# A change to a kernel

A Trainium2 kernel in raw Bass. Each change is traced through the code before it is run; then its result is given, and at the end why.

## The reference

~~~python
import numpy as np
import jax
import jax.numpy as jnp
def _softmax(x, axis=-1):
    return jax.nn.softmax(x, axis=axis)
def _gelu(x):
    return jax.nn.gelu(x, approximate=True)
def _silu(x):
    return jax.nn.silu(x)
def _sigmoid(x):
    return jax.nn.sigmoid(x)
def _layernorm(x, axis=-1, eps=1e-05):
    m = jnp.mean(x, axis=axis, keepdims=True)
    v = jnp.var(x, axis=axis, keepdims=True)
    return (x - m) / jnp.sqrt(v + eps)
def _scatter_add(tgt, idx, src, axis=0):
    return tgt.at[idx].add(src)
def _segment_sum(src, seg, n):
    return jax.ops.segment_sum(src, seg, n)
kernel_name = 'mk_decoder_preln_d1_seqx_r4_526f86'
def setup_inputs(seed: int=0):
    np.random.seed(seed)
    _w = jnp.asarray
    def _rec_inputs():
        import jax
        import jax.numpy as jnp
        _rk = jax.random.key(seed)
        x = 7.22e-05 + 1 * jax.random.normal(jax.random.fold_in(_rk, 1), (4, 512, 512), jnp.float32)
        _lenS = 512 - jax.random.randint(jax.random.fold_in(_rk, 7), (4,), 0, max(1, 512 // 4) + 1, jnp.int32)
        _lenS2 = 512 - jax.random.randint(jax.random.fold_in(_rk, 8), (4,), 0, max(1, 512 // 4) + 1, jnp.int32)
        _ctx_2048P = jax.random.normal(jax.random.fold_in(_rk, 11), (4, 16, 512), jnp.float32)
        _ctx_2048c = jax.random.dirichlet(jax.random.fold_in(_rk, 511), 0.3 * jnp.ones((16,), jnp.float32), (4, 512))
        _ctx_2048t = jnp.einsum('bsk,bkd->bsd', _ctx_2048c, _ctx_2048P)
        _ctx_2048t = _ctx_2048t * jax.lax.rsqrt(jnp.mean(jnp.square(_ctx_2048t)) + 1e-12) * 0.953939
        ctx_2048 = 4.13588e-05 + 0.999923 * (_ctx_2048t + 0.3 * jax.random.normal(jax.random.fold_in(_rk, 611), (4, 512, 512), jnp.float32))
        return (x, ctx_2048)
    x, ctx_2048 = _rec_inputs()
    def _L0_attn_setup():
        import jax, jax.numpy as jnp
        import numpy as np
        B, S, D = (2, 512, 512)
        H, G = (32, 8)
        GS = H // G
        HD = D // H
        key = jax.random.key(seed)
        ks = jax.random.split(key, 5)
        x = jax.random.normal(ks[0], (B, S, D), dtype=jnp.float32)
        Wq = jax.random.normal(ks[1], (D, D), dtype=jnp.float32) * 0.02
        Wk = jax.random.normal(ks[2], (G * HD, D), dtype=jnp.float32) * 0.02
        Wv = jax.random.normal(ks[3], (G * HD, D), dtype=jnp.float32) * 0.02
        Wo = jax.random.normal(ks[4], (D, D), dtype=jnp.float32) * 0.02
        return {'x': x, 'Wq': Wq, 'Wk': Wk, 'Wv': Wv, 'Wo': Wo}
    _L0_attn_all = _L0_attn_setup()
    _L0_attn_in = {k: v for k, v in _L0_attn_all.items() if k in ('Wq', 'Wk', 'Wv', 'Wo')}
    del _L0_attn_all
    def _L0_xattn_setup():
        import jax, jax.numpy as jnp
        import numpy as np
        N_HEAD = 8
        key = jax.random.key(seed)
        k1, k2, k3 = jax.random.split(key, 3)
        b, d, m = (4, 256, 512)
        c, n = (256, 512)
        q = jax.random.normal(k1, (b, d, m), dtype=jnp.float32)
        k = jax.random.normal(k2, (d // d * b, d, n), dtype=jnp.float32).reshape(b, d, n)
        v = jax.random.normal(k3, (b, c, n), dtype=jnp.float32)
        return {'q': q, 'k': k, 'v': v}
    _L0_xattn_all = _L0_xattn_setup()
    _L0_xattn_in = {k: v for k, v in _L0_xattn_all.items() if k in ()}
    del _L0_xattn_all
    def _L0_ffn_setup():
        import jax, jax.numpy as jnp
        import numpy as np
        EPS = 1e-05
        def _quant_weight(w):
            scale = jnp.mean(jnp.abs(w)) + EPS
            wq = jnp.clip(jnp.round(w / scale), -1.0, 1.0)
            return (wq, scale)
        def _quant_act(x):
            s = jnp.max(jnp.abs(x), axis=-1, keepdims=True) / 127.0 + EPS
            xq = jnp.clip(jnp.round(x / s), -128.0, 127.0)
            return (xq, s)
        def _qlinear(x, w):
            wq, ws = _quant_weight(w)
            xq, xs = _quant_act(x)
            y = jnp.einsum('bsi,oi->bso', xq, wq)
            return y * xs * ws
        key = jax.random.key(seed)
        k1, k2, k3, k4 = jax.random.split(key, 4)
        H, I = (512, 2048)
        x = jax.random.normal(k1, (4, 1024, H), dtype=jnp.float32)
        w_gate = jax.random.normal(k2, (I, H), dtype=jnp.float32) * (1.0 / np.sqrt(H))
        w_up = jax.random.normal(k3, (I, H), dtype=jnp.float32) * (1.0 / np.sqrt(H))
        w_down = jax.random.normal(k4, (H, I), dtype=jnp.float32) * (1.0 / np.sqrt(I))
        return {'x': x, 'w_gate': w_gate, 'w_up': w_up, 'w_down': w_down}
    _L0_ffn_all = _L0_ffn_setup()
    _L0_ffn_in = {k: v for k, v in _L0_ffn_all.items() if k in ('w_gate', 'w_up', 'w_down')}
    del _L0_ffn_all
    return {'x': x, 'ctx_2048': ctx_2048, 'L0_attn_Wq': _L0_attn_in['Wq'], 'L0_attn_Wk': _L0_attn_in['Wk'], 'L0_attn_Wv': _L0_attn_in['Wv'], 'L0_attn_Wo': _L0_attn_in['Wo'], 'L0_ffn_w_gate': _L0_ffn_in['w_gate'], 'L0_ffn_w_up': _L0_ffn_in['w_up'], 'L0_ffn_w_down': _L0_ffn_in['w_down']}
def reference(x, ctx_2048, L0_attn_Wq, L0_attn_Wk, L0_attn_Wv, L0_attn_Wo, L0_ffn_w_gate, L0_ffn_w_up, L0_ffn_w_down):
    import jax
    import jax.numpy as jnp
    def _L0_attn_ref(x, Wq, Wk, Wv, Wo):
        import jax, jax.numpy as jnp
        import numpy as np
        B, S, D = (2, 512, 512)
        H, G = (32, 8)
        GS = H // G
        HD = D // H
        b, s, _ = x.shape
        q = (x @ Wq.T).reshape(b, s, G, GS, HD)
        k = (x @ Wk.T).reshape(b, s, G, HD)
        v = (x @ Wv.T).reshape(b, s, G, HD)
        scores = jnp.einsum('bqgjd,bkgd->bgjqk', q, k) / np.sqrt(HD).astype(np.float32)
        qpos = jnp.arange(s)
        mask = qpos[:, None] < qpos[None, :]
        scores = jnp.where(mask, -jnp.inf, scores)
        w = jax.nn.softmax(scores, axis=-1)
        ctx = jnp.einsum('bgjqk,bkgd->bqgjd', w, v).reshape(b, s, D)
        return ctx @ Wo.T
    def _L0_xattn_ref(q, k, v):
        import jax, jax.numpy as jnp
        import numpy as np
        N_HEAD = 8
        b, d, m = q.shape
        c = v.shape[1]
        h = N_HEAD
        qh = q.reshape(b * h, d // h, m)
        kh = k.reshape(b * h, d // h, -1)
        vh = v.reshape(b * h, c // h, -1)
        scale = 1.0 / jnp.sqrt(jnp.asarray(d // h, dtype=q.dtype))
        qk = jnp.einsum('bdm,bdn->bmn', qh, kh) * scale
        sm = jax.nn.softmax(qk, axis=-1)
        ret = jnp.einsum('bmn,bcn->bcm', sm, vh)
        return ret.reshape(b, c, m)
    def _L0_ffn_ref(x, w_gate, w_up, w_down):
        import jax, jax.numpy as jnp
        import numpy as np
        EPS = 1e-05
        def _quant_weight(w):
            scale = jnp.mean(jnp.abs(w)) + EPS
            wq = jnp.clip(jnp.round(w / scale), -1.0, 1.0)
            return (wq, scale)
        def _quant_act(x):
            s = jnp.max(jnp.abs(x), axis=-1, keepdims=True) / 127.0 + EPS
            xq = jnp.clip(jnp.round(x / s), -128.0, 127.0)
            return (xq, s)
        def _qlinear(x, w):
            wq, ws = _quant_weight(w)
            xq, xs = _quant_act(x)
            y = jnp.einsum('bsi,oi->bso', xq, wq)
            return y * xs * ws
        gate = jax.nn.silu(_qlinear(x, w_gate))
        up = _qlinear(x, w_up)
        return _qlinear(gate * up, w_down)
    x = x + _L0_attn_ref(_layernorm(x, axis=-1), L0_attn_Wq, L0_attn_Wk, L0_attn_Wv, L0_attn_Wo)
    x = x + _L0_xattn_ref(_layernorm(x, axis=-1), ctx_2048, ctx_2048)
    x = x + _L0_ffn_ref(_layernorm(x, axis=-1), L0_ffn_w_gate, L0_ffn_w_up, L0_ffn_w_down)
    return x
_drawn_inputs = setup_inputs
def setup_inputs(seed=0):
    import zlib
    import numpy as np
    out = dict(_drawn_inputs(seed))
    spreads = {}
    factors = {'L0_attn_Wq': 8.0, 'L0_attn_Wk': 7.743}
    for name, (base, spread) in spreads.items():
        noise = np.random.default_rng([zlib.crc32(name.encode()), seed]).standard_normal(out[name].shape)
        drawn = base * np.exp(spread * noise) if base else spread * noise
        out[name] = jnp.asarray(drawn.astype(out[name].dtype))
    for name, factor in factors.items():
        out[name] = (out[name] * factor).astype(out[name].dtype)
    return out
~~~

## The kernel

This version passes the check below. Parts that the changes do not touch are left out, as marked.

~~~python
import numpy as np
import concourse.bass as bass
from concourse import mybir
from contextlib import ExitStack
F32 = mybir.dt.float32
F32R = mybir.dt.float32r
BF16 = mybir.dt.bfloat16
ALU = mybir.AluOpType
ACT = mybir.ActivationFunctionType
AX = mybir.AxisListType
P = 128
BATCH, SEQ, DIM = 4, 512, 512
TOKENS = BATCH * SEQ
TILES = TOKENS // P
TPB = SEQ // P
KD = DIM // P
HEADS, GROUPS, HDIM = 32, 8, 16
GSZ = HEADS // GROUPS
XHEADS, XROWS = 8, 64
FF = 2048
KF = FF // P
# ... lines 22 to 24 left out
NEG = -1e30
LOWEST = -3e38
STACK = 96
# ... lines 28 to 39 left out
class Store:
    def __init__(self, nc, ctx, phase, sems_ctx):
        self.nc, self.ctx, self.phase, self.sems_ctx = nc, ctx, phase, sems_ctx
    def sb(self, name, shape, dt=F32):
        return self.ctx.enter_context(self.nc.sbuf_tensor(f"{self.phase}_{name}", shape, dt))
    def ps(self, name, shape, dt=F32):
        return self.ctx.enter_context(self.nc.psum_tensor(f"{self.phase}_{name}", shape, dt))
    def sem(self, name):
        return self.sems_ctx.enter_context(self.nc.semaphore(f"{self.phase}_{name}"))
    def sems(self, name, n=UNROLL):
        return [self.sem(f"{name}{k}") for k in range(n)]
class Steps:
    COUNT = BATCH * GROUPS
    LAST = COUNT + 5
    BLOCKS = GSZ * TPB
    STACK_LOADS = 6
    HEADROWS = GSZ * HDIM
    OUT, TURN = "out", "turn"
    EARLY_STEPS, EARLY_BANKS, BANKS = 2, 2, 4
    def __init__(self):
        units = []
        for j in range(0, GSZ, 2):
# ... lines 62 to 65 left out
        for i in range(self.LAST):
# ... lines 67 to 70 left out
    def bank(self, keep, i, k):
# ... lines 72 to 81 left out
def first_scores(nc, pe, st, keep, i, k):
# ... lines 83 to 88 left out
    for j, qt, c in st.units[k]:
        w = (qt + 1) * P
        last = nc.tensor.matmul(st.bank(keep, i, k)[:, c:c + w], keep["qs"][0:STACK, s, j, qt * P:(qt + 1) * P], keep["ks"][0:STACK, s, 0:w],
                                start=True, stop=True)
    last.then_inc(keep["p1_full"], 1)
def turn_maxima(nc, pe, st, keep, i):
    if 0 <= i - 1 < st.COUNT:
        pe.wait_ge(keep["p1_used"], st.use[i - 1, st.nu - 1] + 1)
        bank_free(pe, st, keep, i, st.TURN)
        nc.tensor.transpose(st.bank(keep, i, st.TURN)[0:st.BLOCKS, 0:P], keep["mx"][:, (i - 1) % 2, :], keep["ident"][:]).then_inc(keep["p1_full"], 1)
def keep_maxima(nc, dve, st, keep, i, k, junk):
    bank = st.bank(keep, i, k)
    slots = junk.shape[1] // 2
    dve.wait_ge(keep["p1_full"], st.use[i, k] + 1)
    for n, (j, qt, c) in enumerate(st.units[k]):
        w, col = (qt + 1) * P, TPB * j + qt
        dve.sem_inc(keep["dve_passed"], 1)
        best = nc.vector.tensor_tensor_reduce(out=junk[:, 2 * (st.use[i, k] % slots) + n, 0:w], in0=bank[:, c:c + w],
# ... lines 107 to 109 left out
def split_maxima(nc, dve, st, keep, i):
    j = i - 1
    maxima = st.bank(keep, i, st.TURN)[0:st.BLOCKS, 0:P]
# ... lines 113 to 120 left out
def load_stacks(sp, st, scr, keep, i):
    b, g, s = i // GROUPS, i % GROUPS, i % UNROLL
    qs, ks = keep["qs"], keep["ks"]
# ... lines 124 to 129 left out
    for qpart, count in ((0, 3), (1, 2), (2, 1)):
        rows = slice(first * HDIM, (first + count) * HDIM)
        src = scr["qp"][qpart, bass.ds(DIM * b + st.HEADROWS * g, st.HEADROWS), :].rearrange("(r j) c -> r (j c)", r=HDIM)
        sp.dma_start(qs[rows, s, :, :].rearrange("p j c -> p (j c)"),
                     src.unsqueeze(1).broadcast_to([HDIM, count, GSZ * SEQ])).then_inc(keep["stacks_in"][s], 16)
# ... lines 135 to 137 left out
def load_maxima(sp, st, keep, j):
    sp.wait_ge(keep["p1_used"], st.use[j + 1, st.TURN] + 1)
    for part in range(2):
        sp.dma_start(keep["qs"][STACK + part:STACK + part + 1, j % UNROLL, :, :].rearrange("p j c -> p (j c)"),
                     keep["mrow"][:, j % UNROLL, part, :]).then_inc(keep["m_in"][j % UNROLL], 16)
def place_attention(nc, ctx, keep, st):
# ... lines 144 to 146 left out
        keep[name] = ctx.enter_context(nc.sbuf_tensor(f"b_{name}", shape, dt))
    for name in ("wg", "tok"):
        at[name] = keep["at"][name]
    here("probs", [P, 2, GSZ * sum(SEQ - kb * P for kb in range(TPB))])
# ... lines 151 to 170 left out
    bank = {n: ctx.enter_context(nc.psum_tensor(f"ab_{n}", [P, SEQ], F32)) for n in ("e0", "e1", "t0", "t1", "j0", "j1", "j2", "pv")}
    keep["p1_early"] = [bank["e0"], bank["e1"]]
    keep["p1"] = [bank["t0"], bank["t1"], bank["e1"], bank["e0"]]
    keep["a_tr"], keep["a_pj"], keep["pv"] = [bank["t0"], bank["t1"]], [bank["j0"], bank["j1"], bank["j2"]], bank["pv"]
    keep["p2"] = [bank["j2"], bank["j0"], bank["j1"]]
def attention(nc, io, scr, keep):
    st = Steps()
    with ExitStack() as ctx:
# ... lines 179 to 183 left out
        def _(sp):
# ... lines 185 to 187 left out
        def _(pool):
# ... lines 189 to 191 left out
        def _(act):
# ... lines 193 to 195 left out
        def _(dve):
# ... lines 197 to 199 left out
        def _(pe):
            projections["tensor"](pe)
            heads["tensor"](pe)
def project_qkv(nc, ctx, io, scr, keep, st):
# ... lines 204 to 210 left out
    PJ = 3
# ... lines 212 to 214 left out
    veps = m.sb("veps", [P, TPB]); veps_done = m.sem("veps_done")
# ... lines 216 to 223 left out
    x0_in, w_in = m.sems("x0_in", TPB), {t: m.sem(f"w_in_{t}") for t in ("wk", "wq", "wv")}
    wof_in = m.sem("wof_in")
    consts, ident_z = m.sem("consts"), m.sem("ident_z")
    ones_set = m.sem("ones_set")
    w_high = m.sem("w_high")
    w_split = m.sem("w_split")
    x_in, stat_done, aggr_done, rstd_done, normed = (m.sem(s) for s in ("x_in", "stat", "aggr", "rstd", "normed"))
    transposed, hi_done, lo_done = m.sem("transposed"), m.sem("hi_done"), m.sem("lo_done")
    projected, part_h, rest_done, part_m, part_l = (m.sem(s) for s in ("projected", "part_h", "rest_done", "part_m", "part_l"))
    parts_out = keep["parts_out"]
    v_projected, v_read, v_turned, v_kept = m.sem("v_projected"), m.sem("v_read"), m.sem("v_turned"), m.sem("v_kept")
    wst_in = m.sems("wst_in", 3)
    abs_done, total, scaled = m.sem("abs_done"), m.sem("total"), m.sem("scaled")
    wo_high, padded = m.sem("wo_high"), m.sem("padded")
# ... lines 238 to 296 left out
    def gpsimd(pool):
        nc.gpsimd.memset(keep["minus_half"][:], -0.5)
        nc.gpsimd.memset(keep["ident"][:], 0.0)
        nc.gpsimd.memset(keep["identb"][:], 0.0)
        nc.gpsimd.memset(keep["mask_qk"][:], 0.0)
        nc.gpsimd.memset(keep["mask_kq"][:], 0.0).then_inc(ident_z, 1)
        pool.wait_ge(ident_z, 1)
        for name in ("ident", "identb"):
            nc.gpsimd.affine_select(out=keep[name][:], in_=keep[name][:], compare_op=ALU.not_equal, fill=1.0,
                                    base=0, pattern=[[-1, P]], channel_multiplier=1)
        nc.gpsimd.affine_select(out=keep["mask_qk"][:, SEQ - P:], in_=keep["mask_qk"][:, SEQ - P:],
                                compare_op=ALU.is_ge, fill=NEG, base=0, pattern=[[-1, P]], channel_multiplier=1)
        nc.gpsimd.affine_select(out=keep["mask_kq"][:], in_=keep["mask_kq"][:], compare_op=ALU.is_ge, fill=NEG,
                                base=0, pattern=[[0, GSZ], [1, P]], channel_multiplier=-1).then_inc(consts, 1)
# ... lines 311 to 335 left out
        nc.gpsimd.memset(keep["ks"][STACK:P, :, :], 1.0).then_inc(padded, 1)
# ... lines 337 to 496 left out
    def tensor(pe):
        def rouse(n):
            for _ in range(n):
                nc.tensor.matmul(pj[0][:, 0:P], ones[:], ones[:], start=True, stop=True)
        pe.wait_ge(ones_set, 1)
        rouse(12)
        pe.wait_ge(consts, 1)
        def turn(b, t):
# ... lines 505 to 507 left out
            for k in range(KD):
                last = nc.tensor.transpose(turned(b, t)[:, k, :], xn[:, t, k * P:(k + 1) * P], keep["ident"][:])
            last.then_inc(transposed, 1)
        def turn_v(b):
            pe.wait_ge(v_read, b + 1)
            for t in range(TPB):
                last = nc.tensor.transpose(pv[:, t, :], vts[:, t * P:(t + 1) * P], keep["ident"][:])
            last.then_inc(v_turned, 1)
        def tile(b, idx):
# ... lines 517 to 519 left out
            if t == V_TILE:
                if b > 0:
                    pe.wait_ge(v_kept, b)
                bank = pv.rearrange("p t c -> p (t c)")
            else:
                g = NT * b + PARTED.index(t)
                if g >= PJ:
                    pe.wait_ge(rest_done, g - PJ + 1)
                bank = pj[g % PJ][:]
            n = 0
            for k in range(KD):
                for wp, xp in ((whi, xhi), (whi, xlo), (wlo, xhi)):
                    last = nc.tensor.matmul(bank, wp[:, k, columns(t)], xp[:, b % 2, k, :], start=n == 0, stop=n == 3 * KD - 1)
                    n += 1
            last.then_inc(v_projected if t == V_TILE else projected, 1)
        def early(b, idx):
            for i, k in early_after(b, idx):
                if k == st.TURN:
                    turn_maxima(nc, pe, st, keep, i)
                else:
                    first_scores(nc, pe, st, keep, i, k)
        for t in range(TPB):
            turn(0, t)
            if t == 1:
                rouse(2)
        rouse(4)
        for b in range(BATCH):
            more = b + 1 < BATCH
            pe.wait_ge(lo_done, TPB * (b + 1))
            tile(b, 0)
            early(b, 0)
            tile(b, 1)
            early(b, 1)
            tile(b, 2)
            early(b, 2)
            if more:
                turn(b + 1, 0)
                turn(b + 1, 1)
            tile(b, 3)
            early(b, 3)
            if more:
                turn(b + 1, 2)
                turn(b + 1, 3)
            tile(b, 4)
            early(b, 4)
            turn_v(b)
            if not more:
                pe.wait_ge(abs_done, 3 * BATCH)
                nc.tensor.matmul(tr[0][:, 0, 0:3 * BATCH], ones[:], asum[:].rearrange("p w b -> p (w b)"), start=True,
                                 stop=True).then_inc(total, 1)
            tile(b, 5)
            early(b, 5)
    keep.update(padded=padded, rest_done=rest_done, part_l=part_l, lo_done=lo_done, scaled=scaled, v_kept=v_kept)
    return {"sync": sync, "gpsimd": gpsimd, "scalar": scalar, "vector": vector, "tensor": tensor}
def self_attention(nc, ctx, io, scr, keep, st):
    STEPS, LAST = st.COUNT, st.LAST
    BANKS2 = 3
    OUT, TURN = st.OUT, st.TURN
    HEADROWS = st.HEADROWS
    m = Store(nc, ctx, "b", keep["semaphores"])
    qs, ks, mx = keep["qs"], keep["ks"], keep["mx"]
    width = [SEQ - kb * P for kb in range(TPB)]
    at = [GSZ * sum(width[:kb]) for kb in range(TPB)]
    probs, junk, osb, wst = (keep[n] for n in ("probs", "junk", "osb", "wst"))
    rec = m.sb("rec", [P, 2, TPB, GSZ])
    tok = keep["tok"]
    CH, PART = 2048, 512
    p2, pv = keep["p2"], keep["pv"]
    p1_full, p1_used, m_in = keep["p1_full"], keep["p1_used"], keep["m_in"]
    scores, exps = m.sem("scores"), m.sem("exps")
    weighted, osb_full = m.sem("weighted"), m.sem("osb_full")
    rec_done = m.sem("rec_done")
    wst_in, wq1, wq2 = m.sems("wst_in", 2), m.sem("wq1"), m.sem("wq2")
    EXPS = []
    for kb in range(TPB):
        EXPS.append((kb, 0, GSZ, 0, P))
        rest = width[kb] - P
        if rest:
            EXPS += [(kb, j, SEQ // rest, P, rest) for j in range(0, GSZ, SEQ // rest)]
    EXPS_OF = [sum(e[0] <= kb for e in EXPS) for kb in range(TPB)]
    NE = len(EXPS)
    def pblock(s, kb):
        return probs[:, s, at[kb]:at[kb] + GSZ * width[kb]].rearrange("p (j w) -> p j w", j=GSZ)
    def sync(sp):
        for i in range(st.EARLY_STEPS, LAST):
            if UNROLL <= i < STEPS:
                sp.wait_ge(scores, NE * (i - UNROLL + 1))
                load_stacks(sp, st, scr, keep, i)
            j = i - 2
            if 0 < j < STEPS:
                load_maxima(sp, st, keep, j)
    def gpsimd(pool):
        weights = (("w_gate", keep["wg"]), ("w_up", keep["wu"]), ("w_down", keep["wd"]))
        LOADS = KD * FF // CH
        PARTS = CH // PART
        def load(c):
            w, name = c // LOADS, weights[c // LOADS][0]
            if due(PARTS * (c - 1)):
                pool.wait_ge(wq2, PARTS * (c - 1))
            pool.dma_start(wst[:, c % 2, :], io[name][:, bass.ds(CH * (c % LOADS), CH)]).then_inc(wst_in[c % 2], 16)
        def quantise(t):
            c, part = divmod(t, PARTS)
            if part == 0:
                if c + 1 < 3 * LOADS:
                    load(c + 1)
                pool.wait_ge(wst_in[c % 2], 16 * (c // 2 + 1))
            w = c // LOADS
            raw = wst[:, c % 2, PART * part:PART * (part + 1)]
            start = CH * (c % LOADS) + PART * part
            out = weights[w][1][:].rearrange("p k n -> p (k n)")[:, start:start + PART]
            nc.gpsimd.tensor_scalar(raw, raw, keep["winv"][:, w:w + 1], MAGIC, ALU.mult, ALU.add).then_inc(wq1, 1)
            pool.wait_ge(wq1, t + 1)
            nc.gpsimd.tensor_scalar(out, raw, MAGIC, None, ALU.subtract).then_inc(wq2, 1)
            pool.wait_ge(wq2, t + 1)
            nc.gpsimd.tensor_scalar(out, out, 1.0, -1.0, ALU.min, ALU.max)
        NPARTS = BATCH * (DIM // P + 1)
        pool.wait_ge(keep["rest_done"], NPARTS)
        load(0)
        pool.wait_ge(keep["part_l"], NPARTS)
        for t, out in enumerate(keep["parts_out"]):
            pool.wait_ge(out, 16 * (BATCH - 1 if t == DIM // P - 1 else BATCH))
        pool.wait_ge(keep["last_out"], 16)
        pool.wait_ge(keep["scaled"], 3)
        for t in range(3 * LOADS * PARTS):
            quantise(t)
    def scalar(act):
        for i in range(LAST):
            j, j3 = i - 2, i - 3
            def exponential(n):
                if not 0 <= j < STEPS:
                    return
                kb, j0, nj, c, w = EXPS[n]
                if n == 0 and due(j - 1):
                    act.wait_ge(weighted, j - 1)
                act.wait_ge(scores, NE * j + n + 1)
                nc.scalar.activation(pblock(j % 2, kb)[:, j0:j0 + nj, c:c + w],
                                     p2[(NE * j + n) % BANKS2][:, 0:nj * w].rearrange("p (j c) -> p j c", j=nj),
                                     ACT.Exp, scale=float(HDIM) ** -0.5).then_inc(exps, 1)
            for n in range(5):
                exponential(n)
            if 0 <= j3 < STEPS:
                act.wait_ge(weighted, j3 + 1)
                if due(j3 - 1):
                    act.wait_ge(p1_full, st.use[j3 + 2, OUT] + 1)
                nc.scalar.activation(osb[:, j3 % 2, :], pv[:], ACT.Copy).then_inc(osb_full, 1)
            for n in range(5, NE):
                exponential(n)
    def vector(dve):
        def keep_outputs(i):
            j = i - 4
            dve.wait_ge(p1_full, st.use[i, OUT] + 1)
            turned = st.bank(keep, i, OUT)[:].rearrange("p (t j d) -> p t j d", t=TPB, j=GSZ)
            nc.vector.reciprocal(rec[:, j % 2, :, :], turned[:, :, :, HDIM]).then_inc(rec_done, 1)
            dve.wait_ge(rec_done, j + 1)
            b, g = j // GROUPS, j % GROUPS
            nc.vector.tensor_tensor(tok[:, TPB * b:TPB * (b + 1), HEADROWS * g:HEADROWS * (g + 1)].rearrange("p t (j d) -> p t j d", j=GSZ),
                                    turned[:, :, :, 0:HDIM], rec[:, j % 2, :, :].unsqueeze(3).broadcast_to([P, TPB, GSZ, HDIM]),
                                    ALU.mult).then_inc(p1_used, 1)
        for i in range(st.EARLY_STEPS, LAST):
            for k in st.order:
                if (i, k) not in st.use:
                    continue
                if k == OUT:
                    keep_outputs(i)
                elif k == TURN:
                    split_maxima(nc, dve, st, keep, i)
                else:
                    keep_maxima(nc, dve, st, keep, i, k, junk)
    def tensor(pe):
        pe.wait_ge(keep["lo_done"], TILES)
        pe.wait_ge(keep["scaled"], 1)
        pe.wait_ge(keep["padded"], 2)
        for i in range(st.EARLY_STEPS, LAST):
            j2, j3, j4 = i - 2, i - 3, i - 4
            def turn_outputs():
                if 0 <= j4 < STEPS:
                    pe.wait_ge(osb_full, j4 + 1)
                    bank_free(pe, st, keep, i, OUT)
                    for t in range(TPB):
                        last = nc.tensor.transpose(st.bank(keep, i, OUT)[:, t * P:(t + 1) * P], osb[:, j4 % 2, t * P:(t + 1) * P], keep["ident"][:])
                    last.then_inc(p1_full, 1)
            def second_scores(n):
                if not 0 <= j2 < STEPS:
                    return
                kb, j0, nj, c, w = EXPS[n]
                s, unit = j2 % UNROLL, NE * j2 + n
                if n == 0:
                    pe.wait_ge(m_in[s], 32 * (j2 // UNROLL + 1))
                if due(unit - BANKS2 + 1):
                    pe.wait_ge(exps, unit - BANKS2 + 1)
                else:
                    pe.wait_ge(keep["rest_done"], BATCH * (DIM // P + 1) - BANKS2 + unit + 1)
                bank = p2[unit % BANKS2][:, 0:nj * w]
                last = nc.tensor.matmul(bank, ks[0:STACK + 2, s, kb * P:(kb + 1) * P],
                                        qs[0:STACK + 2, s, j0:j0 + nj, kb * P + c:kb * P + c + w], start=True, stop=c > 0)
                if c == 0:
                    last = nc.tensor.matmul(bank, keep["identb"][:], keep["mask_kq"][:].rearrange("p j c -> p (j c)"), start=False, stop=True)
                last.then_inc(scores, 1)
            def weigh(kb):
                if not 0 <= j3 < STEPS:
                    return
                if kb == 0:
                    if due(j3):
                        pe.wait_ge(osb_full, j3)
                    else:
                        pe.wait_ge(keep["v_kept"], BATCH)
                pe.wait_ge(exps, NE * j3 + EXPS_OF[kb])
                v = keep["v"][:, j3, kb, :]
                for j in range(GSZ):
                    last = nc.tensor.matmul(pv[2 * HDIM * j:2 * HDIM * (j + 1), kb * P:], v, pblock(j3 % 2, kb)[:, j, :],
                                            start=kb == 0, stop=kb == TPB - 1, skip_group_check=True)
                if kb == TPB - 1:
                    last.then_inc(weighted, 1)
            def F(k):
                first_scores(nc, pe, st, keep, i, k)
            S, W = second_scores, weigh
            F(0); S(0); F(1); S(1)
            turn_outputs()
            F(2); S(2)
            turn_maxima(nc, pe, st, keep, i)
            F(3); S(3)
            F(4); S(4)
            W(0); W(1); W(2); W(3)
            F(5); S(5); F(6); S(6); F(7); S(7); F(8); S(8); F(9); S(9); S(10)
    return {"sync": sync, "gpsimd": gpsimd, "scalar": scalar, "vector": vector, "tensor": tensor}
def rest_of_layer(nc, io, scr, keep, out):
    H = XROWS
    RUNS = DIM // H
    HEADS_X = BATCH * XHEADS
    PAIRS = HEADS_X // 2
    SCALE = float(XROWS) ** -0.5
    BANKS = 3
    PSLOTS, QSLOTS = 5, 5
    NB = FF // 512
    with ExitStack() as ctx:
        m = Store(nc, ctx, "r", keep["semaphores"])
        tok = keep["tok"]
        SLOT = 4 * KD * DIM
        def placed(name, shape, dt=F32):
            at = -(-nc.sbuf_base // 32) * 32
            return m.sb(name, shape, dt), at
        def over(name, shape, at, dt=F32):
            return nc.alloc_sbuf_tensor_at(f"r_{name}", shape, dt, offset=at)
        qh, qh_at = placed("qh", [P, QSLOTS, DIM], F32R)
        kk, kk_at = placed("kk", [P, UNROLL, DIM], F32R)
        kh, kh_at = placed("kh", [P, 2, DIM], F32R)
        probs, probs_at = placed("probs", [P, PSLOTS, KD, DIM])
        k2 = m.sb("k2", [P, 2, DIM]); ql = m.sb("ql", [P, UNROLL, DIM], F32R)
        vt = m.sb("vt", [P, UNROLL, KD, H])
        halves = m.sb("halves", [P, 2, DIM]); total = m.sb("total", [P, UNROLL, DIM])
        mx = m.sb("mx", [P, 2, KD]); mrow = m.sb("mrow", [KD, UNROLL, P], F32R)
        den = m.sb("den", [P, DIM]); few = m.sb("few", [2 * RUNS, 2, H]); inv = m.sb("inv", [2 * RUNS, 2, H])
        rden = m.sb("rden", [P, DIM]); y = m.sb("y", [P, 2, DIM])
        stats = m.sb("stats", [P, 2, 6]); mv = m.sb("mv", [P, 2, 2]); rstd = m.sb("rstd", [P, 2]); shift = m.sb("shift", [P, 2]); veps = m.sb("veps", [P, 2])
        zn = m.sb("zn", [P, 2, DIM]); zq = m.sb("zq", [P, 2, DIM], BF16); zt = m.sb("zt", [P, 2, KD, P], BF16)
        hi = over("hi", [P, 2, KD, P], probs_at, F32R); lo = over("lo", [P, 2, KD, P], probs_at + SLOT // 2, F32R)
        o_in = over("x_in", [P, UNROLL, DIM], probs_at + SLOT)
        xn = over("xn", [P, 2, DIM], probs_at + 2 * SLOT)
        xh = over("xh", [P, UNROLL, DIM], probs_at + 3 * SLOT, F32R); xl = over("xl", [P, UNROLL, DIM], probs_at + 4 * SLOT, F32R)
        h = over("h", [P, 2, FF], probs_at + 2 * SLOT); hq = over("hq", [P, 2, FF], probs_at + 4 * SLOT, BF16)
        ht = [over(f"ht{k}", [P, KF, P], at, BF16) for k, at in enumerate((kk_at, kk_at + 2 * KF * P, probs_at))]
        silu = over("silu", [P, 2, DIM], kh_at); res = over("res", [P, UNROLL, DIM], qh_at)
        amax = m.sb("amax", [P, 2]); sx = m.sb("sx", [P, 2]); cg = m.sb("cg", [P, 3]); cu = m.sb("cu", [P, 3])
        hpart = m.sb("hpart", [P, 2, NB]); hmax = m.sb("hmax", [P, 2]); htrue = m.sb("htrue", [P, 2]); sh = m.sb("sh", [P, 2]); fh = m.sb("fh", [P, 2])
        cd = m.sb("cd", [P, UNROLL]); ix = m.sb("ix", [P, 2]); ih = m.sb("ih", [P, 2])
        p1 = [m.ps(f"p1{k}", [P, DIM]) for k in range(BANKS)]
        p2 = [m.ps(f"p2{k}", [P, DIM]) for k in range(BANKS)]
        pn = m.ps("pn", [P, DIM]); pd = m.ps("pd", [P, DIM])
        tr = [p2[0][:].rearrange("p (k c) -> p k c", k=KD), p2[1][:].rearrange("p (k c) -> p k c", k=KD)]
        pj = [p2[2], pn]
        pg, pu, pf = p1, p2, [pd, pn]
        x_in, stored = m.sems("x_in"), m.sems("stored")
        C = {n: m.sem("c_" + n) for n in ("turned", "hi", "lo", "projected", "x1", "stat", "aggr", "veps", "rstd", "normed", "xh", "xl")}
        k_in, qh_in, m_in, vt_in = m.sems("k_in", 2), m.sems("qh_in"), m.sems("m_in"), m.sems("vt_in", 2)
        padded = m.sem("padded")
        kk_done, kh_done, kl_done = m.sem("kk_done"), m.sem("kh_done"), m.sem("kl_done")
        p1_full, p1_used = m.sem("p1_full"), m.sem("p1_used")
        scores, exps, halved, totalled, summed, weighted = (m.sem(s) for s in ("scores", "exps", "halved", "totalled", "summed", "weighted"))
        den_kept, few_in, inv_done, inv_out, rden_in = (m.sem(s) for s in ("den_kept", "few_in", "inv_done", "inv_out", "rden_in"))
        y_kept, y_done, x2_done = m.sem("y_kept"), m.sem("y_done"), m.sem("x2_done")
        y_out, zt_in, ht_in = m.sems("y_out"), m.sems("zt_in", 2), m.sems("ht_in", 2)
        S = {n: m.sem("f_" + n) for n in ("veps", "ix", "stat", "aggr", "rstd", "xscale", "factors", "xr", "xq", "gate", "up", "silu",
                                          "prod", "hpart", "hscale", "fh", "cd", "hr", "hq", "down", "y")}
# ... lines 803 to 838 left out
        def _(sp):
# ... lines 840 to 948 left out
        def _(pool):
# ... lines 950 to 977 left out
            def attend_context(i):
                j = i - 4
                if 0 <= j < HEADS_X:
                    pool.wait_ge(exps, KD * (j + 1))
# ... lines 982 to 1016 left out
        def _(act):
# ... lines 1018 to 1055 left out
            def attend_context(i):
                j = i - 3
                def exponential(n):
# ... lines 1059 to 1073 left out
                    nc.scalar.activation(probs[:, j % PSLOTS, n, :], p2[(KD * j + n) % BANKS][:], ACT.Exp, scale=SCALE).then_inc(exps, 1)
# ... lines 1075 to 1079 left out
                if p is not None:
# ... lines 1081 to 1083 left out
                    nc.scalar.activation(den[:], pd[:], ACT.Copy).then_inc(den_kept, 1)
# ... lines 1085 to 1141 left out
        def _(dve):
# ... lines 1143 to 1236 left out
                    nc.vector.scalar_tensor_tensor(out=res[:, j % UNROLL, :], in0=pf[j % 2][:], scalar=cd[:, j % UNROLL:j % UNROLL + 1],
                                                   in1=tok[:, j, :], op0=ALU.mult, op1=ALU.add).then_inc(S["y"], 1)
                def scale_tokens(j):
                    if not 0 <= j < TILES:
                        return
                    s = j % 2
                    c, f = slice(s, s + 1), slice(j % 3, j % 3 + 1)
                    dve.wait_ge(S["rstd"], j + 1)
                    if due(j - 1):
                        dve.wait_ge(S["xq"], j - 1)
                    nc.vector.tensor_scalar(zn[:, s, :], tok[:, j, :], mv[:, s, 0:1], rstd[:, c], ALU.subtract, ALU.mult).then_inc(S["xscale"], 1)
                    dve.wait_ge(S["xscale"], 3 * j + 1)
                    nc.vector.tensor_reduce(amax[:, c], zn[:, s, :], AX.X, ALU.max, apply_absolute_value=True).then_inc(S["xscale"], 1)
                    dve.wait_ge(S["xscale"], 3 * j + 2)
                    if due(j - 1):
                        dve.wait_ge(S["xr"], j - 1)
                    nc.vector.tensor_scalar(sx[:, c], amax[:, c], 1.0 / 127.0, Q_EPS, ALU.mult, ALU.add).then_inc(S["xscale"], 1)
                    dve.wait_ge(S["xscale"], 3 * j + 3)
                    nc.vector.reciprocal(ix[:, c], sx[:, c]).then_inc(S["ix"], 1)
                    nc.vector.tensor_scalar(cg[:, f], sx[:, c], keep["wscale"][:, 0:1], None, ALU.mult)
                    nc.vector.tensor_scalar(cu[:, f], sx[:, c], keep["wscale"][:, 1:2], None, ALU.mult).then_inc(S["factors"], 1)
                if i <= LATE:
                    scale_tokens(i - 1)
                product(0)
                chunk_max(0)
                if i < TILES:
                    dve.wait_ge(x2_done, i + 1)
                    moments(S, i, tok[:, i, :])
                if i - 5 != HELD:
                    result(i - 5)
                product(1)
                chunk_max(1)
                product(2)
                chunk_max(2)
                if i >= LATE:
                    scale_tokens(i)
                product(3)
                chunk_max(3)
                j = i - 2
                if 0 <= j < TILES:
                    s = j % 2
                    c = slice(s, s + 1)
                    dve.wait_ge(S["hpart"], NB * (j + 1))
                    nc.vector.tensor_reduce(hmax[:, c], hpart[:, s, :], AX.X, ALU.max).then_inc(S["hscale"], 1)
                    dve.wait_ge(S["hscale"], 4 * j + 1)
                    nc.vector.tensor_scalar(htrue[:, c], hmax[:, c], cu[:, j % 3:j % 3 + 1], 1.0 / 127.0, ALU.mult, ALU.mult).then_inc(S["hscale"], 1)
                    dve.wait_ge(S["hscale"], 4 * j + 2)
                    nc.vector.tensor_scalar(sh[:, c], htrue[:, c], Q_EPS, None, ALU.add).then_inc(S["hscale"], 1)
                    dve.wait_ge(S["hscale"], 4 * j + 3)
                    nc.vector.reciprocal(ih[:, c], sh[:, c]).then_inc(S["hscale"], 1)
                    dve.wait_ge(S["hscale"], 4 * j + 4)
                    if due(2 * (j - 1)):
                        dve.wait_ge(S["hr"], 2 * (j - 1))
                    nc.vector.tensor_scalar(fh[:, c], cu[:, j % 3:j % 3 + 1], ih[:, c], None, ALU.mult).then_inc(S["fh"], 1)
                    nc.vector.tensor_scalar(cd[:, j % UNROLL:j % UNROLL + 1], sh[:, c], keep["wscale"][:, 2:3], None, ALU.mult).then_inc(S["cd"], 1)
                if i - 5 == HELD:
                    result(HELD)
            in_turn(attend_output, early, attend_context, feed, first=(24, 27))
        @block.tensor
        def _(pe):
            def attend_output(i):
                if i < TILES:
                    if due(i - 1):
                        pe.wait_ge(C["lo"], i - 1)
                    for k in range(KD):
                        last = nc.tensor.transpose(tr[i % 2][:, k, :], tok[:, i, k * P:(k + 1) * P], keep["ident"][:])
                    last.then_inc(C["turned"], 1)
                j = i - 1
                if 0 <= j < TILES:
                    pe.wait_ge(C["lo"], j + 1)
                    if due(j - 1):
                        pe.wait_ge(C["x1"], j - 1)
                    n = 0
                    for k in range(KD):
                        for xp, wp in ((hi, "wo_hi"), (hi, "wo_lo"), (lo, "wo_hi")):
                            last = nc.tensor.matmul(pj[j % 2][:], xp[:, j % 2, k, :], keep[wp][:, k, :], start=n == 0,
                                                    stop=n == 3 * KD - 1)
                            n += 1
                    last.then_inc(C["projected"], 1)
            def first_scores(i, n):
                if i > HEADS_X:
                    return
                j, k = i - 1, n if n < TURN else n + 1
                if n == 0:
                    pe.wait_ge(qh_in[j % UNROLL], 32 * (j // UNROLL + 1))
                    pe.wait_ge(kl_done, j + 1)
                if due(use(i, k) - BANKS + 1):
                    pe.wait_ge(p1_used, use(i, k) - BANKS + 1)
                nc.tensor.matmul(p1[use(i, k) % BANKS][:], qh[:, j % QSLOTS, n * P:(n + 1) * P], kk[:, j % UNROLL, :], start=True,
                                 stop=True).then_inc(p1_full, 1)
            def turn_maxima(i):
                j = i - 2
                if 0 <= j < HEADS_X:
                    pe.wait_ge(p1_used, use(j + 1, KD) + 1)
                    if due(use(i, TURN) - BANKS + 1):
                        pe.wait_ge(p1_used, use(i, TURN) - BANKS + 1)
                    nc.tensor.transpose(p1[use(i, TURN) % BANKS][0:KD, 0:P], mx[:, j % 2, :], keep["ident"][:]).then_inc(p1_full, 1)
            def early(c):
                if score_at(c) is not None:
                    i, n = score_at(c)
                    first_scores(i, n)
                    if n == TURN - 1:
                        turn_maxima(i)
            def attend_context(i):
                def second_scores(n):
                    j = i - 3
                    if not 0 <= j < HEADS_X:
                        return
                    if n == 0:
                        if j == 0:
                            pe.wait_ge(C["lo"], TILES)
                            pe.wait_ge(C["x1"], TILES - 1)
                        pe.wait_ge(m_in[j % UNROLL], 32 * (j // UNROLL + 1))
                        pe.wait_ge(kh_done, j + 1)
                    g = KD * j + n
                    if due(g - BANKS + 1):
                        pe.wait_ge(exps, g - BANKS + 1)
                    bank, blk = p2[g % BANKS], slice(n * P, (n + 1) * P)
                    nc.tensor.matmul(bank[:], kk[:, j % UNROLL, blk], qh[:, j % QSLOTS, :], start=True, stop=False)
                    nc.tensor.matmul(bank[:], kh[:, j % 2, blk], ql[:, j % UNROLL, :], start=False, stop=True).then_inc(scores, 1)
                def weigh(p, nb):
                    if nb == 0:
                        if due(p):
                            pe.wait_ge(y_kept, p)
                        else:
                            pe.wait_ge(C["x1"], TILES)
                        pe.wait_ge(vt_in[p % 2], 32 * (p // 2 + 1))
                    for a in range(2):
                        j = 2 * p + a
                        if nb == 0:
                            pe.wait_ge(exps, KD * (j + 1))
                        last = nc.tensor.matmul(pn[a * H:(a + 1) * H, :], vt[:, j % UNROLL, nb, :], probs[:, j % PSLOTS, nb, :],
                                                start=nb == 0, stop=nb == KD - 1, skip_group_check=True)
                    if nb == KD - 1:
                        last.then_inc(weighted, 1)
                def sum_probs(p):
# ... lines 1373 to 1375 left out
                    for a in range(2):
                        last = nc.tensor.matmul(pd[a * H:(a + 1) * H, :], keep["ones64"][:], total[:, (2 * p + a) % UNROLL, :], start=True, stop=True)
                    last.then_inc(summed, 1)
# ... lines 1379 to 1391 left out
            def feed(i):
                def gate_up(n):
# ... lines 1394 to 1397 left out
                    if n == 0:
                        pe.wait_ge(zt_in[j % 2], 16 * (j // 2 + 1))
                        if j == 0:
                            pe.wait_ge(p1_used, P1_USES)
                            pe.wait_ge(exps, KD * HEADS_X)
                    for bank, w, free, full in ((pg, "wg", "silu", "gate"), (pu, "wu", "prod", "up")):
                        if due(g - BANKS + 1):
                            pe.wait_ge(S[free], g - BANKS + 1)
                        for k in range(KD):
                            last = nc.tensor.matmul(bank[g % BANKS][:], zt[:, j % 2, k, :], keep[w][:, k, n * 512:(n + 1) * 512],
                                                    start=k == 0, stop=k == KD - 1)
                        last.then_inc(S[full], 1)
                for n in range(NB):
                    gate_up(n)
                def down(j):
# ... lines 1413 to 1421 left out
                    for k in range(KF):
                        last = nc.tensor.matmul(pf[j % 2][:], ht[j % 3][:, k, :], keep["wd"][:, k, :], start=k == 0, stop=k == KF - 1)
                    last.then_inc(S["down"], 1)
# ... lines 1425 to 1429 left out
def decoder(nc, io, out):
# ... lines 1431 to 1437 left out
    with ExitStack() as ctx:
        def sb(name, shape, dt=F32):
            return ctx.enter_context(nc.sbuf_tensor(name, shape, dt))
        def sems(name, n):
            return [ctx.enter_context(nc.semaphore(f"{name}{k}")) for k in range(n)]
        keep = {
            "semaphores": ctx,
            "dve_passed": ctx.enter_context(nc.semaphore("dve_passed")), "pool_passed": ctx.enter_context(nc.semaphore("pool_passed")),
            "ident": sb("ident", [P, P]), "identb": sb("identb", [P, P], BF16), "ones64": sb("ones64", [P, XROWS]),
# ... lines 1447 to 1455 left out
        with ExitStack() as early:
            for name in ("wo_hi", "wo_lo"):
                keep[name] = ctx.enter_context(nc.sbuf_tensor(name, [P, KD, DIM], F32R, side="right"))
            for name, shape, dt in (("mask_qk", [P, SEQ], BF16), ("mask_kq", [P, GSZ, P], BF16), ("v", [P, BATCH * GROUPS, TPB, 2 * HDIM], F32),
                                    ("qs", [P, UNROLL, GSZ, SEQ], BF16), ("ks", [P, UNROLL, SEQ], BF16), ("mx", [P, 2, GSZ * TPB], F32),
                                    ("mrow", [GSZ * TPB, UNROLL, 2, P], BF16)):
# ... lines 1462 to 1464 left out
def layouts(inputs):
# ... lines 1466 to 1469 left out
    return {
# ... lines 1471 to 1473 left out
        "wq": np.ascontiguousarray(a["L0_attn_Wq"].reshape(GROUPS, GSZ, HDIM, DIM).transpose(3, 0, 2, 1).reshape(DIM, DIM)),
# ... lines 1475 to 1488 left out
~~~

## The check

Each version is built for the chip and then run in the instruction-level simulator with its race detector on. The run must end, and the outputs must be finite and agree with the reference within bounds. A version can fail by a data race, a semaphore race, a deadlock, NaN or inf, wrong values, a read of memory that it has not written, or a refusal by the build. The simulator fills memory that was never written with NaN and refuses most reads of bytes that still belong to an earlier tile.

## Change 1, to the kernel above

~~~diff
--- before.py
+++ after.py
@@ -590,6 +590,7 @@
     weighted, osb_full = m.sem("weighted"), m.sem("osb_full")
     rec_done = m.sem("rec_done")
     wst_in, wq1, wq2 = m.sems("wst_in", 2), m.sem("wq1"), m.sem("wq2")
+    masked = m.sem("masked")
     EXPS = []
     for kb in range(TPB):
         EXPS.append((kb, 0, GSZ, 0, P))
@@ -640,8 +641,27 @@
             pool.wait_ge(out, 16 * (BATCH - 1 if t == DIM // P - 1 else BATCH))
         pool.wait_ge(keep["last_out"], 16)
         pool.wait_ge(keep["scaled"], 3)
-        for t in range(3 * LOADS * PARTS):
-            quantise(t)
+        def mask(j, kb):
+            if not 0 <= j < STEPS:
+                return
+            pool.wait_ge(exps, NE * j + EXPS_OF[kb - 1] + 1 if kb else NE * j + 1)
+            diagonal = pblock(j % 2, kb)[:, :, 0:P]
+            nc.gpsimd.affine_select(out=diagonal, in_=diagonal, compare_op=ALU.is_ge, fill=0.0, base=0,
+                                    pattern=[[0, GSZ], [1, P]], channel_multiplier=-1).then_inc(masked, 1)
+        UNITS = 3 * LOADS * PARTS
+        due_by = [min(UNITS, 2 * (j + 1)) for j in range(STEPS + 1)]
+        t = 0
+        for j in range(STEPS + 1):
+            mask(j - 1, 2)
+            mask(j - 1, 3)
+            if t < due_by[j]:
+                quantise(t)
+                t += 1
+            mask(j, 0)
+            if t < due_by[j]:
+                quantise(t)
+                t += 1
+            mask(j, 1)
     def scalar(act):
         for i in range(LAST):
             j, j3 = i - 2, i - 3
@@ -711,9 +731,7 @@
                     pe.wait_ge(keep["rest_done"], BATCH * (DIM // P + 1) - BANKS2 + unit + 1)
                 bank = p2[unit % BANKS2][:, 0:nj * w]
                 last = nc.tensor.matmul(bank, ks[0:STACK + 2, s, kb * P:(kb + 1) * P],
-                                        qs[0:STACK + 2, s, j0:j0 + nj, kb * P + c:kb * P + c + w], start=True, stop=c > 0)
-                if c == 0:
-                    last = nc.tensor.matmul(bank, keep["identb"][:], keep["mask_kq"][:].rearrange("p j c -> p (j c)"), start=False, stop=True)
+                                        qs[0:STACK + 2, s, j0:j0 + nj, kb * P + c:kb * P + c + w], start=True, stop=True)
                 last.then_inc(scores, 1)
             def weigh(kb):
                 if not 0 <= j3 < STEPS:
@@ -724,6 +742,7 @@
                     else:
                         pe.wait_ge(keep["v_kept"], BATCH)
                 pe.wait_ge(exps, NE * j3 + EXPS_OF[kb])
+                pe.wait_ge(masked, TPB * j3 + kb + 1)
                 v = keep["v"][:, j3, kb, :]
                 for j in range(GSZ):
                     last = nc.tensor.matmul(pv[2 * HDIM * j:2 * HDIM * (j + 1), kb * P:], v, pblock(j3 % 2, kb)[:, j, :],
~~~

### Trace

1. Hunks in order.
 - Hunk 1 adds semaphore `masked` to the heads phase.
 - Hunk 2 replaces the Pool's 48-trip `quantise` loop by one that interleaves `quantise(t)` with `mask(j, kb)`. The latter is an in-place `affine_select` on `pblock(j % 2, kb)[:, :, 0:P]`, waiting on `exps` and incrementing `masked`.
 - Hunk 3 removes the second matmul (`identb` by `mask_kq`) into `p2[unit % 3]` and sets `stop=True` on the first.
 - Hunk 4 adds `pe.wait_ge(masked, TPB * j3 + kb + 1)` in `weigh`.

2. The `exps` thresholds. `width` is 512, 384, 256, 128. `EXPS` gets, for kb 0, a diagonal entry plus four rests of 384; for kb 1, a diagonal plus two rests (512 // 256 = 2 heads each); for kb 2, a diagonal plus one; for kb 3, only the diagonal. So NE = 11 and `EXPS_OF` = [5, 8, 10, 11]. The diagonals are entries 0, 5, 8, 10. The conditional expression parses as `(NE * j + EXPS_OF[kb - 1] + 1) if kb else (NE * j + 1)`. For j = 0 the waits are 1, 6, 9, 11; for j = 15 they are 166, 171, 174, 176; for j = 31 they are 342, 347, 350, 352. Each is exactly the count after the diagonal's activation. ACT is strict FIFO and alone increments `exps`, so the diagonal has been written when the mask starts.

3. Does the mask touch bytes that ACT is still writing? While mask(0, 0) runs, ACT may run entries 1 to 4, which write `[:, j0:j0 + nj, 128:512]`. The mask reads and writes columns 0 to 127 of each head. The head stride in kb 0 is 512 elements, so the ranges interleave but share no byte. The same split holds for kb 1 (128:384) and kb 2 (128:256). Kb 3 has no rest. `at` separates the blocks. No conflict by bytes.

4. Order and count of `masked`. Trip j = 0: mask(-1, 2) and mask(-1, 3) return, then quantise(0), mask(0, 0), quantise(1), mask(0, 1). Trip 1: mask(0, 2), mask(0, 3), quantise(2), mask(1, 0), quantise(3), mask(1, 1). Trip 32: mask(31, 2), mask(31, 3), and mask(32, ·) return. The order is kb 0, 1, 2, 3 for each step, 128 increments in all, so count 4j + kb + 1 is reached by mask(j, kb). PE waits for 1 to 4 at step 0, 61 to 64 at step 15, 125 to 128 at step 31. Only the Pool increments it, and the Trainium skill's TensorE page gives GPSIMD as strict FIFO per Q7. An instruction's completion needs all eight cores' writes drained, so no later mask can stand for an earlier one.

5. Is the slot free of PE when it is rewritten? Step j uses slot j % 2. ACT's n = 0 entry waits `weighted >= j - 1` when due, which means weigh(j - 2) is complete; for j = 2 that is 1. weigh(j - 2) itself waited for all four masks of j - 2. So Pool(j - 2) precedes PE(j - 2), which precedes ACT(j), which precedes mask(j) through `exps`. Both the write over the mask's old bytes and the mask over PE's old reads are ordered. Steps 0 and 1 have no predecessor in the slot.

6. Does the Pool's shifted work still finish? LOADS = 4 * 2048 / 2048 = 4, PARTS = 4, UNITS = 48. `due_by[j]` is 2(j + 1) capped at 48. At trip 0, t goes 0 to 2; at trip 11, 22 to 24; at trip 23, 46 to 48. From trip 24, 48 < 48 is false. All 48 units run in ascending order, with the same loads and the same `wq1`/`wq2` waits. The final clamp of each unit is still unsignalled, but the next unit's data lie in another 512 columns and the Pool masks touch only `probs`. The wst reuse wait is at `PARTS * (c - 1)`: load(2) in quantise(4) waits `wq2 >= 4`, which units 0 to 3 have met.

7. Can PE and Pool wait on each other? Before the loop the Pool waits for `rest_done` 20, `part_l` 20, the `parts_out` DMAs, `last_out` and `scaled` 3. The first two count the 20 K and Q tiles of the projections. The lines that signal `last_out` and `scaled` are left out; `scaled` is returned by the projection phase and PE itself waits for its first count. No printed line of the heads' PE, ACT or sync programs increments any of them. Nothing printed makes them depend on a weigh.

8. Steady state, i = 18. PE issues S(0) to S(4) for step 16, then W for step 15. The W waits need masks of step 15, hence `exps` 176. Step 15's eleven exponentials are in ACT's trip 17. ACT's trip 17 also waits `weighted >= 15` (step 14), issued by PE in trip 17. The scores of step 15 were all issued by S(10) in PE's trip 17. Pool trip 16 does mask(15, 2) and mask(15, 3) before it waits on step 16, and the quantises in between wait only for DMA and the Pool. No cycle. At the start, i = 3, W(0) needs masks of step 0: mask(0, 3) is in Pool trip 1, before mask(1, 0). At the end, i = 34, W of step 31 needs mask(31, 3), in Pool trip 32, before which no missing increment is awaited. No cycle there either.

9. Does the mask keep the right triangle? Partition p is key kb * 128 + p, free column c is query kb * 128 + c. The predicate c - p >= 0 keeps the value, otherwise 0.0. That is the predicate of `mask_kq`, where NEG = -1e30 gave exp = 0. The result in `probs` matches. `v` has 32 columns with the denominator column, so the sum also sees zeros.

10. The removed matmul: the remaining one has start and stop true and at most 512 columns, one bank. Entry 0 covers 4 heads times 128 = 512, the whole bank. `last` is defined before `then_inc(scores, 1)`. GpSimd gets an SBUF operand only, with the same pattern shape as the `mask_kq` fill. The mask is partition-local, so the warning on reads across Q7 cores does not apply.

11. What does exp now see above the diagonal? The row maximum, taken with `mask_qk`, covers allowed keys only. Query 0 has only key 0. With the factors 8 and 7.743, q has deviation about 3.62 and k about 3.50 per element, so scaled scores deviate by about 12.7. A forbidden score minus s00 is typically 33 at its largest over 127 keys and needs 88.7 to overflow fp32. With |q| above average and s00 near -2.5 deviations it reaches 70 to 85. Roughly one chance in a thousand per row over 128 first rows leaves overflow possible, near a tenth. An inf would be selected away before `weigh` reads it, but it would count as inf on the way if checked there. Later query blocks have at least 128 allowed keys, so the gap is small.

12. Weighing: counts, slots, predicate and liveness all close. The riskiest new access is the Pool's in-place rewrite of the diagonal between ACT's write and PE's read; `pe.wait_ge(masked, TPB * j3 + kb + 1)` closes it. The residue is the possible exp overflow of step 11, ahead of unseen `last_out` lines. The forecast is a pass.

Verdict before the run: it passes the check (chance of passing: 80 in 100).

### Result

The version produced NaN or inf.

~~~text
NonfiniteError: dt.float32@ab_j2_set:[[512, 128], [1, 512]]_acted has 89 nonfinite elements, 0.13580322265625%
~~~

## Trying a fix

Step 11 found this fault: an exponential read from `ab_j2`, which is `p2[0]`, overflowed at 89 of 128 x 512 elements. That exceeds its estimate, so no block's gap is trusted. Every diagonal's scores need an upper bound before `ACT.Exp`, on VectorE because the Pool cannot reach PSUM.

~~~diff
--- before.py
+++ after.py
@@ -591,5 +591,5 @@
     rec_done = m.sem("rec_done")
     wst_in, wq1, wq2 = m.sems("wst_in", 2), m.sem("wq1"), m.sem("wq2")
-    masked = m.sem("masked")
+    masked, capped = m.sem("masked"), m.sem("capped")
     EXPS = []
     for kb in range(TPB):
@@ -673,4 +673,6 @@
                     act.wait_ge(weighted, j - 1)
                 act.wait_ge(scores, NE * j + n + 1)
+                if c == 0:
+                    act.wait_ge(capped, TPB * j + kb + 1)
                 nc.scalar.activation(pblock(j % 2, kb)[:, j0:j0 + nj, c:c + w],
                                      p2[(NE * j + n) % BANKS2][:, 0:nj * w].rearrange("p (j c) -> p j c", j=nj),
@@ -696,14 +698,25 @@
                                     turned[:, :, :, 0:HDIM], rec[:, j % 2, :, :].unsqueeze(3).broadcast_to([P, TPB, GSZ, HDIM]),
                                     ALU.mult).then_inc(p1_used, 1)
+        def cap_diagonal(i, n):
+            j = i - 2
+            kb, j0, nj, c, w = EXPS[n]
+            if c > 0 or not 0 <= j < STEPS:
+                return
+            unit = NE * j + n
+            dve.wait_ge(scores, unit + 1)
+            bank = p2[unit % BANKS2][:, 0:nj * w]
+            nc.vector.tensor_scalar(bank, bank, 64.0, None, ALU.min).then_inc(capped, 1)
         for i in range(st.EARLY_STEPS, LAST):
             for k in st.order:
-                if (i, k) not in st.use:
-                    continue
-                if k == OUT:
-                    keep_outputs(i)
-                elif k == TURN:
-                    split_maxima(nc, dve, st, keep, i)
-                else:
-                    keep_maxima(nc, dve, st, keep, i, k, junk)
+                if (i, k) in st.use:
+                    if k == OUT:
+                        keep_outputs(i)
+                    elif k == TURN:
+                        split_maxima(nc, dve, st, keep, i)
+                    else:
+                        keep_maxima(nc, dve, st, keep, i, k, junk)
+                if k not in (OUT, TURN):
+                    cap_diagonal(i, k)
+            cap_diagonal(i, NE - 1)
     def tensor(pe):
         pe.wait_ge(keep["lo_done"], TILES)
~~~

Diagonal scores stop at 64, so the exponential stays below e^16; allowed scores lie near or below zero and keep their values, and the Pool still zeroes the forbidden ones. `scores`, `capped` and `exps` order PE, VectorE, ACT and the bank's reuse. The caps follow PE's order of units 0, 5, 8 and 10. The left-out `st.order` is the main risk, since a different order could deadlock; one more semaphore is a small one. Chance of passing: 85 in 100.

The patched version passed the check.

The run confirms that bounded diagonal scores clear the nonfinite exponential and that the `capped` waits do not deadlock or race; it was not run on a chip. The patch cures the fault and keeps the Pool mask. VectorE gains a pass, and each diagonal's exponential must wait for it. Whether every kb needs the cap is unproven. "below e^16" should read at most e^16. Placing the caps guessed at `st.order`.

## Why change 1 failed

The check fails a version for NaN or inf, and here it did so on an intermediate value. Before the change, `mask_kq` with its fill NEG = -1e30 reached the scores ahead of `ACT.Exp`, so forbidden entries became 0 there. Hunk 3 removes that matmul, so `ACT.Exp` met the forbidden scores unmasked, some of them far above the row maximum, and overflowed.

On a chip the select is meant to put 0.0 over these entries before `weigh`; whether an inf would do harm there is unsettled and was not run.

The trace in hindsight. Step 11 found the mechanism and priced it wrongly: "leaves overflow possible, near a tenth". The tail odds were asserted without being worked out, and only query 0 was counted, although queries 1, 2 and the next few also have very few allowed keys. The deviation of 12.7 also took tokens and weights as independent, while `setup_inputs` draws both from `jax.random.key(seed)`; so many overflows in one unit do not fit that estimate. Its closing claim that later query blocks have a small gap rests on the same estimate; the patched version caps all four diagonals and does not test it.

Step 11 also hedged that an inf would count "if checked there", though the check lists NaN or inf as a failure of its own, besides wrong values. Step 12 then called the Pool's in-place rewrite the riskiest access and treated the overflow as residue.

The `exps` thresholds of step 2 and the `masked` counts of step 4 hold, and the patched version uses them unchanged.

To carry over. When a mask moves from before an exponential to after it while the subtracted maximum still covers allowed entries only, bound the forbidden scores above that maximum, starting with rows that have one or few allowed keys, and compare the bound with 88.7 using the scales in the input setup and any seed that the inputs share; where no bound holds, keep the mask before the exponential or cap the scores there, above every allowed value.
